# A change to a kernel

A Trainium2 kernel in raw Bass. Each change is traced through the code before it is run; then its result is given, and at the end why.

## The inputs

From the reference program:

~~~python
kernel_name = 'mk_sandwich_d1_jaxref_r8_f96c2a'
~~~

The reference program's inputs, by name, type and shape:

~~~text
L0_attn_x: float32 [1, 2048, 128]
L0_attn_Wq: float32 [128, 128]
L0_attn_bq: float32 [128]
L0_attn_Wk: float32 [128, 128]
L0_attn_bk: float32 [128]
L0_attn_Wv: float32 [128, 128]
L0_attn_bv: float32 [128]
L0_attn_Wo: float32 [128, 128]
L0_attn_bo: float32 [128]
L0_ffn_w1_w: float32 [512, 128]
L0_ffn_w1_s: float32 [512]
L0_ffn_w2_w: float32 [512, 128]
L0_ffn_w2_s: float32 [512]
L0_ffn_h1_w: float32 [512, 512]
L0_ffn_h1_s: float32 [512]
L0_ffn_h2_w: float32 [512, 512]
L0_ffn_h2_s: float32 [512]
L0_ffn_w3_w: float32 [128, 512]
L0_ffn_w3_s: float32 [128]
~~~

## The kernel

This version passes the check below. Parts that the changes do not touch are left out, as marked.

~~~python
import numpy as np
import concourse.bass as bass
from concourse import mybir
from contextlib import ExitStack
T = 2048
C = 128
H = 16
D = C // H
P = 128
HG = 4
G = H // HG
CH = 512
NC = T // CH
TPC = CH // P
F = 512
FT = F // P
PARTS = 3
KR = PARTS * PARTS * D
VW = D + 1
EPS = 1e-5
LOWEST = -3.0e38
ROPE_BASE = 10000.0
COLS = NC * HG * CH
STEPS = sum(TPC * (c + 1) for c in range(NC))
FIRST_STEP = [sum(TPC * (b + 1) for b in range(c)) for c in range(NC)]
FIRST_PIECE = [sum(HG * TPC * (b + 1) for b in range(c)) for c in range(NC)]
PIECES = sum(HG * TPC * (c + 1) for c in range(NC))
RING = 4
NEG_AT = 2
RINGED = PIECES + NC
MAXBANKS = 3
BASE = 1
CUT_CHUNK = 2
LAG = 3
PACE = 24
def steps_of(dg, chunks):
    return [(dg, c, kt, max(0, kt - TPC * c) * P) for c in chunks for kt in range(TPC * (c + 1))]
def piece_at(c, kc, h, qt):
    n = (kc * HG + h) * TPC + qt
    return FIRST_PIECE[c] + c + n + (1 if n >= NEG_AT else 0)
def neg_at(c):
    return FIRST_PIECE[c + 1] + c + 1 + NEG_AT
def neg_passage(grp, c):
    if c < NC - 1:
        return neg_at(c), neg_at(c) % MAXBANKS
    return RINGED + (0 if isinstance(grp, int) and grp == G - 1 else NEG_AT), NEG_AT % MAXBANKS
def passed_before(grp, at):
    if isinstance(grp, int) and grp == 0 and at <= NEG_AT:
        return at
    return RINGED * grp + at - 1
CUT_AT = piece_at(NC - 1, 1, 0, 0)
def passages(dg, first, last):
    every = {piece_at(c, kc, h, qt): (dg, c, h, qt, kc) for c in range(NC) for kc in range(c + 1)
             for h in range(HG) for qt in range(TPC)}
    every.update({neg_at(c): (dg, c) for c in range(NC - 1)})
    every[NEG_AT] = (dg - 1, NC - 1)
    return [every[n] for n in range(first, min(last, RINGED))]
def order(carried, steps, ring, mlp_input=False):
# ... lines 59 to 63 left out
    small, dve_due, sp_due = [], [], []
    exp_end, pv_end, used = {n: 0.0 for n in range(2 * len(carried))}, {}, []
    loaded, negated = {}, {}
    st, pv, at = HG * len(carried), 0, 0
    free = {"o": None if carried else 0.0, "vg": 0.0, "rows": 0.0}
    finished = [(0.0, c) for c in range(CUT_CHUNK - 1)] if mlp_input else []
    def on(engine, item, ready, cost):
        start = max(t[engine], ready)
        t[engine] = start + cost
        lists[engine].append(item)
        return t[engine]
    def dve_task(item, ready):
        kind, dg, c = item
        cost = {"o_norm": 0.5, "vg": 0.4, "a_copy": 0.6, "y_stats": 2.2, "x_stats": 3.2, "x_norm": 1.1,
                "x_copy": 0.6}[kind]
        end = on("dve", item, ready, cost)
        if kind == "vg":
            free["vg"] = end + hop
        elif kind == "o_norm":
            free["o"] = end + hop
            if c < NC - 1:
                finished.append((end + hop, c))
        elif kind == "a_copy":
            small.append((end + hop, ("a_proj", dg, c)))
        elif kind in ("y_stats", "x_stats"):
            lists["pool"].append(("rsqrt", dg, c, 0 if kind == "y_stats" else 1))
            dve_due.append((end + 1.3, ("x_stats" if kind == "y_stats" else "x_norm", dg, c)))
        elif kind == "x_norm":
            small.append((end + hop, ("x_turn", dg, c)))
        elif kind == "x_copy":
            free["rows"] = end + hop
    def dve_catch_up(now):
        while dve_due and min(dve_due)[0] <= max(now, t["dve"]):
            due = min(dve_due)
            dve_due.remove(due)
            dve_task(due[1], due[0])
    if in_loop:
        for c in range(CUT_CHUNK):
            sp_due.append((0.0, ("q", 1, c)))
            loaded["q", 1, c] = 3.0 * (c + 1)
        for c in range(NC):
            if piece_at(NC - 1, c, HG - 1, TPC - 1) < CUT_AT:
                sp_due.append((0.0, ("km", 1, c)))
                loaded["km", 1, c] = 9.0
    while True:
        dve_catch_up(t["pe"])
        if mlp_input and finished and free["rows"] is not None and at == len(ring):
            ready, c = finished.pop(0)
            small.append((max(ready, free["rows"], used[-1] + hop), ("a_turn", 0, c)))
            free["rows"] = None
        found = []
        if small:
            ready, item = min(small)
            found.append((ready, 0, "small", item))
        if at < len(ring):
            ready = used[at - MAXBANKS] + hop if at >= MAXBANKS else 0.0
            if len(ring[at]) == 2:
                found.append((max(ready, negated.get(ring[at], 0.0)), 1, "neg_turn", ring[at]))
            else:
# ... lines 123 to 125 left out
                waiting = sum(u > t["pe"] for u in used[-MAXBANKS:])
                rank = 1 if (waiting < 1 and ahead < PACE) or ahead < PACE - 2 else 4
                found.append((ready, rank, "piece", ring[at]))
        if st < HG * len(steps):
# ... lines 130 to 157 left out
        start, _, kind, item = min(found, key=lambda f: (max(f[0], t["pe"]), f[1]))
# ... lines 159 to 218 left out
FIRST_HALF = steps_of(0, range(CUT_CHUNK))
START = order([], FIRST_HALF, [e for e in passages(0, 0, CUT_AT) if e[0] == 0])
# ... lines 221 to 223 left out
LOOP = order(FIRST_HALF[-LAG:], steps_of(0, range(CUT_CHUNK, NC)) + steps_of(1, range(CUT_CHUNK)),
             passages(0, CUT_AT, RINGED) + passages(1, 0, CUT_AT))
END = order(FIRST_HALF[-LAG:], steps_of(0, range(CUT_CHUNK, NC)), passages(0, CUT_AT, RINGED)
            + [(0, NC - 1)], True)
def attention_mlp_kernel(nc, x_in, wqkv_in, bqkv_in, wo_in, bo_in, w12_in, h1_in, h2_in, w3_in,
                         scales_in, s3_in, ident_in, mask_in, rope_in, ones_in, out_dram):
    f32, bf16 = mybir.dt.float32, mybir.dt.bfloat16
    ALU, ACT, AX = mybir.AluOpType, mybir.ActivationFunctionType, mybir.AxisListType
    parts_dram = nc.dram_tensor("parts_dram", [2, NC, PARTS, D, H * CH], bf16, kind="Internal").ap()
    ctx = ExitStack()
    with ctx:
        def sb(name, shape, dt=f32):
            return ctx.enter_context(nc.sbuf_tensor(name, shape, dt))
        def sem(name):
            return ctx.enter_context(nc.semaphore(name))
        QA = sb("QA", [P, COLS], bf16)
        KM = sb("KM", [P, COLS], bf16)
        KE = sb("KE", [P, COLS], bf16)
        PR = sb("PR", [P, RING, HG, CH])
        VA = sb("VA", [P, G, T // P, HG, VW])
        VG = sb("VG", [P, T // P, HG, VW])
        X = sb("X", [P, T // P, C])
        AT = sb("AT", [P, T // P, C])
        OT = sb("OT", [P, CH])
        work = sb("work", [P, 5632])
        XN = sb("XN", [P, TPC, C])
        XT = sb("XT", [P, CH])
        pieces3 = sb("pieces3", [P, TPC, PARTS, 2 * C], bf16)
        piecesT = sb("piecesT", [P, 2 * PARTS, CH], bf16)
        wqkv = sb("wqkv", [P, 3 * C])
        bqkv = sb("bqkv", [P, 3 * C])
        wo = sb("wo", [P, C])
        bo = sb("bo", [P, C])
        s3 = sb("s3", [P, C])
        scales = sb("scales", [P, 4, FT])
        ident = sb("ident", [P, P])
        identb = sb("identb", [P, P], bf16)
# ... lines 261 to 273 left out
        nhalf = sb("nhalf", [P, TPC])
        yb = sb("yb", [P, TPC, C])
        yn = sb("yn", [P, TPC, C])
        ob = sb("ob", [P, TPC, C])
        silu = sb("silu", [P, 2, CH])
        aT = sb("aT", [P, CH])
        X2T = sb("X2T", [P, T])
        def tile2(at):
            return work[:, at:at + TPC * 2 * C].rearrange("p (j n) -> p j n", j=TPC)
        qk, ra, rb, qr, qres = (tile2(n * TPC * 2 * C) for n in range(5))
        at = 5 * TPC * 2 * C
        xstats = work[:, at:at + 6 * T // P].rearrange("p (t n) -> p t n", n=6)
        xmv = work[:, at + 6 * T // P:at + 8 * T // P].rearrange("p (t n) -> p t n", n=2)
        xvar = work[:, at + 8 * T // P:at + 9 * T // P]
        xrstd = work[:, at + 9 * T // P:at + 10 * T // P]
        xhalf = work[:, at + 10 * T // P:at + 11 * T // P]
        w12 = work[:, 0:2 * F].rearrange("p (a n) -> p a n", a=2)
        h1 = work[:, 2 * F:2 * F + FT * F].rearrange("p (k n) -> p k n", k=FT)
        h2 = work[:, 2 * F + FT * F:2 * F + 2 * FT * F].rearrange("p (k n) -> p k n", k=FT)
        w3 = work[:, 2 * F + 2 * FT * F:].rearrange("p (k n) -> p k n", k=FT)
        hA, hB, hC = PR[:, 0], PR[:, 1], PR[:, 2]
        PS = ctx.enter_context(nc.psum_tensor("PS", [P, 8, CH], f32))
        MAXB, OB, MISC = 4, 7, 6
        def parts_bank(c, j):
            first = 0 if isinstance(c, int) and c == NC - 1 else MISC
            return PS[:, first if j % 2 == 0 else OB, :].bitcast(bf16)[:, 0:2 * PARTS * P]
        x_loaded, w_loaded, c_loaded = sem("x_loaded"), sem("w_loaded"), sem("c_loaded")
        idb_ready = sem("idb_ready")
# ... lines 302 to 308 left out
        lo_ready, pt_turned, pt_copied = sem("lo_ready"), sem("pt_turned"), sem("pt_copied")
# ... lines 310 to 320 left out
        vg_ready, pv_done = sem("vg_ready"), sem("pv_done")
        o_copied, o_turned = sem("o_copied"), sem("o_turned")
        at_ready, a_turned, aT_ready = sem("at_ready"), sem("a_turned"), sem("aT_ready")
        proj_ready, proj_used = sem("proj_ready"), sem("proj_used")
        x2n_ready, x2n_turned = sem("x2n_ready"), sem("x2n_turned")
        x2t_ready = sem("x2t_ready")
        mlp_loaded = sem("mlp_loaded")
        up_ready, silu_done, up_used = sem("up_ready"), sem("silu_done"), sem("up_used")
        g1_in, g1_done, g2_in, g2_done = sem("g1_in"), sem("g1_done"), sem("g2_in"), sem("g2_done")
        y_ready, y_used, o_ready, o_stored = sem("y_ready"), sem("y_used"), sem("o_ready"), sem("o_stored")
        vstep = sem("vstep")
        alone = sem("alone")
        from_base = [xn_turned, qk_ready, pt_copied, qkv_ready, pt_turned, pt_stored, lo_ready, y_used, g2_done, up_used, o_stored] + negs_loaded
        block = ctx.enter_context(nc.Block())
        @block.sync
        def _(sp):
# ... lines 337 to 346 left out
            sp.dma_start(s3[:, :], s3_in.broadcast_to([P, C])).then_inc(c_loaded, 16)
            sp.dma_start(scales[:, :, :].rearrange("p a m -> p (a m)"), scales_in).then_inc(c_loaded, 16)
            sp.wait_ge(q_padded, 1)
            sp.wait_ge(k_padded, 2)
            sp.dma_start(KE[KR:KR + PARTS, :], ones_in).then_inc(ones_loaded, 16)
            def load_q(g, c):
                for a in range(PARTS):
                    q = parts_dram[0, c, a, :, bass.ds(g * HG * CH, HG * CH)]
                    sp.dma_start(QA[a * PARTS * D:(a + 1) * PARTS * D, c * HG * CH:(c + 1) * HG * CH],
                                 q.unsqueeze(0).broadcast_to([PARTS, D, HG * CH])).then_inc(q_loaded[c], 16)
            def load_k(dst, loaded, g, c):
                for a in range(PARTS):
                    k = parts_dram[1, c, :, :, bass.ds(g * HG * CH, HG * CH)]
                    sp.dma_start(dst[a * PARTS * D:(a + 1) * PARTS * D, c * HG * CH:(c + 1) * HG * CH],
                                 k).then_inc(loaded[c], 16)
            def load_negs(g, c):
                sp.wait_ge(ps_used, passed_before(g, neg_passage(g, c)[0]) + 1)
                sp.sem_inc(alone, 1)
                rows = QA[KR:KR + PARTS, c * HG * CH:(c + 1) * HG * CH]
                sp.dma_start(rows.rearrange("p (a s) -> p a s", s=P),
                             mT[0:PARTS * HG * TPC, c, :]).then_inc(negs_loaded[c], 16)
            for c in range(NC):
                sp.wait_ge(pt_copied, TPC * (c + 1) + BASE)
                for i in range(2 * PARTS):
                    sp.dma_start(parts_dram[i // PARTS, c, i % PARTS].rearrange("d (h s) -> h d s", h=H),
                                 piecesT[:, i, :]).then_inc(pt_stored, 16)
                if c == NC - 1:
                    load_negs(0, 0)
# ... lines 375 to 377 left out
                load_k(KE, ke_loaded, 0, c)
            def stretch(g, items):
                for kind, dg, c in items:
                    if kind == "neg":
                        load_negs(g + dg, c)
                    elif kind == "q":
                        sp.wait_ge(st_ready, 2 * (STEPS * (g + dg - 1) + FIRST_STEP[c] + TPC * (c + 1)))
                        sp.sem_inc(alone, 1)
                        load_q(g + dg, c)
                    elif kind == "ke":
                        sp.wait_ge(st_ready, 2 * (STEPS * (g + dg - 1) + FIRST_STEP[NC - 1] + TPC * (c + 1)))
                        sp.sem_inc(alone, 1)
                        load_k(KE, ke_loaded, g + dg, c)
                    elif kind == "km":
                        last = passed_before(g + dg - 1, piece_at(NC - 1, c, HG - 1, TPC - 1))
                        sp.wait_ge(ps_ready, last + 1)
                        sp.sem_inc(alone, 1)
                        load_k(KM, km_loaded, g + dg, c)
            stretch(0, [item for item in START["sp"] if item != ("neg", 0, 0)])
            with sp.Fori(0, G - 1) as g:
                stretch(g, LOOP["sp"])
            stretch(G - 1, [item for item in END["sp"] if item[0] == "neg"])
            sp.dma_start(w12[:, :, :].rearrange("p a n -> p (a n)"), w12_in).then_inc(mlp_loaded, 16)
            sp.dma_start(h1, h1_in.rearrange("(k p) n -> p k n", p=P)).then_inc(mlp_loaded, 16)
            sp.dma_start(h2, h2_in.rearrange("(k p) n -> p k n", p=P)).then_inc(mlp_loaded, 16)
            sp.dma_start(w3, w3_in.rearrange("(k p) n -> p k n", p=P)).then_inc(mlp_loaded, 16)
            with sp.Fori(0, NC) as c:
                sp.wait_ge(o_ready, c + 1)
                sp.dma_start(out_dram[bass.ds(c * CH, CH), :].rearrange("(j p) f -> p j f", p=P),
                             ob[:, :, :]).then_inc(o_stored, 16)
            sp.wait_ge(o_stored, 16 * NC + BASE)
        @block.tensor
        def _(pe):
            pe.wait_ge(w_loaded, 64)
            pe.wait_ge(idb_ready, 1)
            def x_turn(c):
                pe.wait_ge(xn_ready, c + 1)
                for j in range(TPC):
                    last = nc.tensor.transpose(PS[:, MAXB, j * P:(j + 1) * P], XN[:, j, :], ident[:, :])
                last.then_inc(xn_turned, 1)
            def qkv(c):
                pe.wait_ge(xt_ready, c + 1)
                for j in range(TPC):
                    if not isinstance(c, int):
                        pe.wait_ge(qk_ready, TPC * (c - 1) + j + 1 + BASE)
                    nc.tensor.matmul(PS[:, j, 0:3 * C], XT[:, j * P:(j + 1) * P], wqkv[:, :],
                                     start=True, stop=True).then_inc(qkv_ready, 1)
            def parts_turn(c, j):
                pe.wait_ge(lo_ready, TPC * c + j + 1 + BASE)
# ... lines 427 to 442 left out
            def ring_free(grp, at):
                if at >= MAXBANKS:
                    pe.wait_ge(ps_used, passed_before(grp, at - MAXBANKS) + 1)
                elif not (isinstance(grp, int) and grp == 0):
                    pe.wait_ge(ps_used, passed_before(grp, 0))
            def stretch(g, items):
                for item in items:
                    kind, c = item[0], item[2]
# ... lines 451 to 453 left out
                    elif kind == "piece":
# ... lines 455 to 463 left out
                        nc.tensor.matmul(PS[:, MAXB + at % MAXBANKS, 0:width], QA[:, q0:q0 + P],
                                         KM[:, k0:k0 + width], start=True, stop=True).then_inc(ps_ready, 1)
                    elif kind == "neg_turn":
                        pe.wait_ge(neg_ready, NC * grp + c + 1)
# ... lines 468 to 488 left out
                    elif kind == "pv":
# ... lines 490 to 493 left out
                        else:
                            pe.wait_ge(exp_done, 2 * (STEPS * grp + step + 1))
                        if kt == 0 and c == 0:
                            pe.wait_ge(vg_ready, grp + 1)
# ... lines 498 to 511 left out
                    elif kind == "a_turn":
                        if c == 0:
                            pe.wait_ge(ps_used, passed_before(G - 1, RINGED) + 1)
                        else:
                            pe.wait_ge(x2t_ready, c)
                        a_turn(c)
                    elif kind == "a_proj":
# ... lines 519 to 521 left out
            def a_turn(c):
                pe.wait_ge(at_ready, NC * (G - 1) + c + 1)
                for j in range(TPC):
                    last = nc.tensor.transpose(PS[:, MISC, j * P:(j + 1) * P], AT[:, TPC * c + j, :], ident[:, :])
                last.then_inc(a_turned, 1)
            def a_proj(c):
                pe.wait_ge(aT_ready, c + 1)
                pe.wait_ge(c_loaded, 80)
                for j in range(TPC):
                    last = nc.tensor.matmul(PS[:, MISC, j * P:(j + 1) * P], aT[:, j * P:(j + 1) * P],
                                            wo[:, :], start=True, stop=True)
                last.then_inc(proj_ready, 1)
            def x2_turn(c, bank):
                pe.wait_ge(x2n_ready, c + 1)
                for j in range(TPC):
                    last = nc.tensor.transpose(PS[:, bank, j * P:(j + 1) * P], yn[:, j, :], ident[:, :])
                last.then_inc(x2n_turned, 1)
            stretch(0, START["pe"])
            with pe.Fori(0, G - 1) as g:
                stretch(g, LOOP["pe"])
            stretch(G - 1, END["pe"])
            def up(c, m):
                if m >= 2:
                    pe.wait_ge(up_used, FT * c + m - 1 + BASE)
                else:
                    pe.wait_ge(g2_done, FT * c + BASE)
                for a in range(2):
                    last = nc.tensor.matmul(PS[:, 2 * (m % 2) + a, :], w12[:, a, m * P:(m + 1) * P],
                                            X2T[:, bass.ds(c * CH, CH)], start=True, stop=True)
                last.then_inc(up_ready, 1)
            def hidden1(c, k):
                pe.wait_ge(up_used, FT * c + k + 1 + BASE)
                for m in range(FT):
                    last = nc.tensor.matmul(PS[:, 4 + m, :], h1[:, k, m * P:(m + 1) * P], hA[:, k, :],
                                            start=(k == 0), stop=(k == FT - 1))
                    if k == FT - 1:
                        last.then_inc(g1_in, 1)
            def hidden2_down(c):
                for k in range(FT):
                    pe.wait_ge(g1_done, FT * c + k + 1)
                    for m in range(FT):
                        last = nc.tensor.matmul(PS[:, m, :], h2[:, k, m * P:(m + 1) * P], hB[:, k, :],
                                                start=(k == 0), stop=(k == FT - 1))
                        if k == FT - 1:
                            last.then_inc(g2_in, 1)
                for k in range(FT):
                    pe.wait_ge(g2_done, FT * c + k + 1 + BASE)
                    for j in range(TPC):
                        last = nc.tensor.matmul(PS[:, 4 + j, 0:C], hC[:, k, j * P:(j + 1) * P], w3[:, k, :],
                                                start=(k == 0), stop=(k == FT - 1))
                last.then_inc(y_ready, 1)
            pe.wait_ge(x2t_ready, NC - 1)
            a_turn(NC - 1)
            pe.wait_ge(mlp_loaded, 64)
            up(0, 0)
            a_proj(NC - 1)
            for m in range(1, FT):
                up(0, m)
            pe.wait_ge(proj_used, NC)
            for k in range(FT):
                hidden1(0, k)
                if k == FT - 2:
                    pe.wait_ge(up_used, FT + BASE)
                    x2_turn(NC - 1, 0)
            pe.wait_ge(x2t_ready, NC)
            hidden2_down(0)
            with pe.Fori(0, NC - 1) as last_c:
                c = last_c + 1
                for m in range(FT):
                    up(c, m)
                pe.wait_ge(y_used, c + BASE)
                for k in range(FT):
# ... lines 594 to 596 left out
        def _(act):
            def x_copy(c):
                act.wait_ge(xn_turned, c + 1 + BASE)
                if not isinstance(c, int):
                    act.wait_ge(qkv_ready, TPC * c + BASE)
                nc.scalar.activation(XT[:, :], PS[:, MAXB, :], ACT.Copy).then_inc(xt_ready, 1)
            def parts(c):
                act.wait_ge(pt_turned, TPC * c + BASE)
                for j in range(TPC):
                    act.wait_ge(qr_ready, TPC * c + j + 1)
                    nc.scalar.activation(pieces3[:, j, 0, :], qr[:, j, :], ACT.Copy).then_inc(hi_ready, 1)
                for j in range(TPC):
                    act.wait_ge(res_ready, TPC * c + j + 1)
                    nc.scalar.activation(pieces3[:, j, 1, :], qres[:, j, :], ACT.Copy).then_inc(mid_ready, 1)
                act.wait_ge(pt_stored, 96 * c + BASE)
                for j in range(TPC):
                    act.wait_ge(pt_turned, TPC * c + j + 1 + BASE)
                    nc.scalar.activation(piecesT[:, :, j * P:(j + 1) * P],
                                         parts_bank(c, j).rearrange("p (i s) -> p i s", s=P), ACT.Copy).then_inc(pt_copied, 1)
            x_copy(0)
            with act.Fori(0, NC - 1) as c:
                x_copy(c + 1)
                parts(c)
            parts(NC - 1)
            def stretch(g, items):
                for item in items:
                    c, grp = item[2], g + item[1]
                    if item[0] == "exp":
                        _, _, _, kt, off, pr = item
                        step = FIRST_STEP[c] + kt
                        if pr == 0 and not (isinstance(grp, int) and grp == 0 and step < RING):
                            act.wait_ge(pv_done, STEPS * grp + step - RING + 1)
                        act.wait_ge(st_ready, 2 * (STEPS * grp + step) + pr + 1)
                        nc.scalar.activation(PR[:, step % RING, 2 * pr:2 * pr + 2, off:CH],
                                             PS[:, 2 * pr:2 * pr + 2, off:CH], ACT.Exp).then_inc(exp_done, 1)
                    else:
                        act.wait_ge(pv_done, STEPS * grp + FIRST_STEP[c] + TPC * (c + 1))
                        if not (isinstance(grp, int) and grp == 0 and c == 0):
                            act.wait_ge(o_turned, NC * grp + c)
                        nc.scalar.activation(OT[:, :], PS[:, OB, :], ACT.Copy).then_inc(o_copied, 1)
            stretch(0, START["act"])
            with act.Fori(0, G - 1) as g:
                stretch(g, LOOP["act"])
            stretch(G - 1, END["act"])
            with act.Fori(0, NC) as c:
                for m in range(FT):
                    act.wait_ge(up_ready, FT * c + m + 1)
                    if m >= 2:
                        act.wait_ge(up_used, FT * c + m - 1 + BASE)
                    else:
                        act.wait_ge(up_used, FT * c + BASE)
                    nc.scalar.activation(silu[:, m % 2, :], PS[:, 2 * (m % 2), :], ACT.Silu,
                                         scale=scales[:, 0, m:m + 1]).then_inc(silu_done, 1)
                for m in range(FT):
                    act.wait_ge(g1_in, FT * c + m + 1)
                    nc.scalar.activation(hB[:, m, :], PS[:, 4 + m, :], ACT.Gelu,
                                         scale=scales[:, 2, m:m + 1]).then_inc(g1_done, 1)
                for m in range(FT):
                    act.wait_ge(g2_in, FT * c + m + 1)
                    nc.scalar.activation(hC[:, m, :], PS[:, m, :], ACT.Gelu,
                                         scale=scales[:, 3, m:m + 1]).then_inc(g2_done, 1)
        @block.gpsimd
        def _(pool):
# ... lines 660 to 666 left out
            def rsqrt(n):
                pool.wait_ge(var_ready, n)
                nc.gpsimd.tensor_tensor(rstd[:, :], var[:, :], nhalf[:, :], ALU.pow).then_inc(rstd_ready, 1)
# ... lines 670 to 677 left out
            def low_parts(c):
                for j in range(TPC):
                    pool.wait_ge(mid_ready, TPC * c + j + 1)
                    nc.gpsimd.tensor_tensor(pieces3[:, j, 2, :], qres[:, j, :], pieces3[:, j, 1, :],
                                            ALU.subtract).then_inc(lo_ready, 1)
            pool.wait_ge(xvar_ready, 1)
            nc.gpsimd.tensor_tensor(xrstd[:, 0:TPC], xvar[:, 0:TPC], xhalf[:, 0:TPC], ALU.pow).then_inc(xrstd_ready, 1)
# ... lines 685 to 687 left out
            with pool.Fori(0, NC) as c:
                turned(c)
                low_parts(c)
            def stretch(g, items):
                for item in items:
                    c, grp = item[2], g + item[1]
                    if item[0] == "rsqrt":
                        rsqrt(2 * c + item[3] + 1)
                    else:
                        _, _, _, kt, off = item
                        step = FIRST_STEP[c] + kt
                        pool.wait_ge(exp_done, 2 * (STEPS * grp + step + 1))
                        pool.sem_inc(alone, 1)
                        diag = PR[:, step % RING, :, off:off + P]
                        nc.gpsimd.affine_select(out=diag, in_=diag, compare_op=ALU.is_ge, fill=0.0, base=0,
                                                pattern=[[0, HG], [1, P]],
                                                channel_multiplier=-1).then_inc(masked, 1)
# ... lines 705 to 713 left out
        def _(dve):
            count, base = [0], [0]
            def link(ins):
                count[0] += 1
                ins.then_inc(vstep, 1)
                dve.wait_ge(vstep, base[0] + count[0])
            def norm_stats(src):
# ... lines 721 to 727 left out
                nc.vector.tensor_scalar(var[:, :], mv[:, :, 1], EPS, None, ALU.add).then_inc(var_ready, 1)
            def normed(dst, src, j):
                return nc.vector.tensor_scalar(dst, src, mv[:, j, 0:1], rstd[:, j:j + 1],
                                               ALU.subtract, ALU.mult)
            nc.vector.memset(QA[P // 2:P, :], 0.0)
            nc.vector.memset(KE[P // 2:P, 0:COLS // 2], 0.0).then_inc(q_padded, 1)
            nc.vector.memset(VA[:, :, :, :, D:VW].rearrange("p g t h v -> p (g t h) v"), 1.0)
            dve.wait_ge(w_loaded, 64)
# ... lines 736 to 784 left out
            def residues(c):
                dve.wait_ge(lo_ready, TPC * c + BASE)
                for j in range(TPC):
                    dve.wait_ge(hi_ready, TPC * c + j + 1)
                    nc.vector.tensor_tensor(qres[:, j, :], qr[:, j, :], pieces3[:, j, 0, :],
                                            ALU.subtract).then_inc(res_ready, 1)
            x_normed(0)
            dve.wait_ge(xrstd_ready, 2)
# ... lines 793 to 799 left out
            dve.wait_ge(c_loaded, 80)
            def stretch(g, items, links):
                base[0], count[0] = links, 0
                for item in items:
                    kind, c = item[0], item[2]
                    grp = g + item[1]
                    if kind == "piece":
                        _, _, _, h, qt, kc = item
                        at = piece_at(c, kc, h, qt)
                        row = h * TPC + qt
                        dve.wait_ge(ps_ready, passed_before(grp, at) + 1)
                        if kc < c:
                            nc.vector.tensor_reduce(mpart[:, row, kc:kc + 1], PS[:, MAXB + at % MAXBANKS, :], AX.X,
                                                    ALU.max).then_inc(ps_used, 1)
                        else:
                            dve.sem_inc(alone, 1)
                            width = (qt + 1) * P
                            nc.vector.tensor_tensor_reduce(junk[:, qt, 0:width], PS[:, MAXB + at % MAXBANKS, 0:width],
                                                           mask[:, CH - width:CH], 1.0, LOWEST, ALU.add, ALU.max,
                                                           mpart[:, row, kc:kc + 1]).then_inc(ps_used, 1)
                    elif kind == "o_clear":
                        dve.wait_ge(pt_copied, NC * TPC + BASE)
                        nc.vector.memset(PS[:, OB, :], 0.0).then_inc(o_clear, 1)
                    elif kind == "neg_split":
                        dve.wait_ge(ps_used, passed_before(grp, piece_at(c, c, HG - 1, TPC - 1)) + 1)
                        hi, mid, lo = (mneg[:, a * HG * TPC:(a + 1) * HG * TPC] for a in range(PARTS))
                        link(nc.vector.tensor_reduce(mx[:, :], mpart[:, :, 0:c + 1], AX.X, ALU.max))
                        link(nc.vector.tensor_scalar(hi, mx[:, :], -1.0, None, ALU.mult))
                        link(nc.vector.scalar_tensor_tensor(out=mres[:, :], in0=mx[:, :], scalar=-1.0, in1=hi,
                                                            op0=ALU.mult, op1=ALU.subtract))
                        link(nc.vector.tensor_copy(mid, mres[:, :]))
                        nc.vector.tensor_tensor(lo, mres[:, :], mid, ALU.subtract).then_inc(neg_ready, 1)
                    elif kind == "neg_copy":
                        at, bank = neg_passage(grp, c)
                        dve.wait_ge(ps_ready, passed_before(grp, at) + 1)
                        dve.wait_ge(negs_loaded[c], 16 * grp + BASE)
                        nc.vector.tensor_copy(mT[0:PARTS * HG * TPC, c, :],
                                              PS[0:PARTS * HG * TPC, MAXB + bank, :].bitcast(bf16)[:, 0:P]
                                              ).then_inc(ps_used, 1)
                    elif kind == "vg":
                        copy_values(grp)
                    elif kind == "o_norm":
                        dve.wait_ge(o_turned, NC * grp + c + 1)
                        o = PS[:, OB, :].rearrange("p (j h v) -> p j h v", j=TPC, h=HG)
                        r = rec[:, :].rearrange("p (j h v) -> p j h v", j=TPC, h=HG)
                        link(nc.vector.reciprocal(r, o[:, :, :, D:VW]))
                        dst = AT[:, TPC * c:TPC * (c + 1), bass.ds(grp * HG * D, HG * D)]
                        nc.vector.tensor_tensor(dst.rearrange("p j (h d) -> p j h d", d=D), o[:, :, :, 0:D],
                                                r.broadcast_to([P, TPC, HG, D]), ALU.mult).then_inc(at_ready, 1)
                    elif kind == "a_copy":
                        a_copy(c)
                    elif kind == "y_stats":
                        y_stats(c)
                    elif kind == "x_stats":
                        x_stats(c)
                    elif kind == "x_norm":
                        x_norm(c)
                    elif kind == "x_copy":
                        x2_copy(c, MISC)
            def a_copy(c):
                dve.wait_ge(a_turned, c + 1)
                nc.vector.tensor_copy(aT[:, :], PS[:, MISC, :]).then_inc(aT_ready, 1)
            def y_stats(c):
                dve.wait_ge(proj_ready, c + 1)
                y = PS[:, MISC, :].rearrange("p (j f) -> p j f", j=TPC)
                bias = bo[:, :].unsqueeze(1).broadcast_to([P, TPC, C])
                nc.vector.tensor_tensor(yb[:, :, :], y, bias, ALU.add).then_inc(proj_used, 1)
                dve.wait_ge(proj_used, c + 1)
                norm_stats(lambda j: yb[:, j, :])
            def x_stats(c):
                dve.wait_ge(rstd_ready, 2 * c + 1)
                if c > 0:
                    dve.wait_ge(x2n_turned, c)
                for j in range(TPC):
                    last = normed(yn[:, j, :], yb[:, j, :], j)
                link(last)
                xc = X[:, TPC * c:TPC * (c + 1), :]
                link(nc.vector.tensor_tensor(xc, xc, yn[:, :, :], ALU.add))
                norm_stats(lambda j: X[:, TPC * c + j, :])
            def x_norm(c):
                dve.wait_ge(rstd_ready, 2 * c + 2)
                for j in range(TPC):
                    last = normed(yn[:, j, :], X[:, TPC * c + j, :], j)
                last.then_inc(x2n_ready, 1)
            def x2_copy(c, bank):
                dve.wait_ge(x2n_turned, c + 1)
                nc.vector.tensor_copy(X2T[:, c * CH:(c + 1) * CH], PS[:, bank, :]).then_inc(x2t_ready, 1)
            def copy_values(grp):
                if not (isinstance(grp, int) and grp == 0):
                    dve.wait_ge(pv_done, STEPS * grp)
                vg = VA[:, bass.ds(grp, 1), :, :, :].rearrange("p g t h v -> p (g t h v)")
                nc.vector.tensor_copy(VG[:, :, :, :].rearrange("p t h v -> p (t h v)"), vg).then_inc(vg_ready, 1)
            def links_in(items):
                return sum({"neg_split": 4, "o_norm": 1}.get(item[0], 0) for item in items)
            copy_values(0)
            first_links = count[0]
            before, per = first_links + links_in(START["dve"]), links_in(LOOP["dve"])
            stretch(0, START["dve"], first_links)
            with dve.Fori(0, G - 1) as g:
                stretch(g, LOOP["dve"], before + per * g)
            stretch(G - 1, END["dve"], before + per * (G - 1))
            def gated(c, m):
                dve.wait_ge(silu_done, FT * c + m + 1)
                nc.vector.scalar_tensor_tensor(out=hA[:, m, :], in0=PS[:, 2 * (m % 2) + 1, :],
                                               scalar=scales[:, 1, m:m + 1], in1=silu[:, m % 2, :],
                                               op0=ALU.mult, op1=ALU.mult).then_inc(up_used, 1)
            def out_stats(c):
                dve.wait_ge(y_ready, c + 1)
                nc.vector.tensor_tensor(yb[:, :, :], PS[:, 4:8, 0:C],
                                        s3[:, :].unsqueeze(1).broadcast_to([P, TPC, C]),
                                        ALU.mult).then_inc(y_used, 1)
                dve.wait_ge(y_used, c + 1 + BASE)
                norm_stats(lambda j: yb[:, j, :])
            def out(c):
                dve.wait_ge(rstd_ready, 2 * NC + c + 1)
                for j in range(TPC):
                    last = normed(yn[:, j, :], yb[:, j, :], j)
                link(last)
                dve.wait_ge(o_stored, 16 * c + BASE)
                nc.vector.tensor_tensor(ob[:, :, :], X[:, bass.ds(TPC * c, TPC), :], yn[:, :, :],
                                        ALU.add).then_inc(o_ready, 1)
            a_copy(NC - 1)
            gated(0, 0)
            y_stats(NC - 1)
            gated(0, 1)
            x_stats(NC - 1)
            gated(0, 2)
            gated(0, 3)
            x_norm(NC - 1)
            x2_copy(NC - 1, 0)
            out_stats(0)
            start, LINKS_M = base[0] + count[0], 3
            with dve.Fori(0, NC - 1) as last_c:
                base[0], count[0] = start + LINKS_M * last_c, 0
                c = last_c + 1
                gated(c, 0)
                gated(c, 1)
                out(last_c)
                gated(c, 2)
                gated(c, 3)
                out_stats(c)
                assert count[0] == LINKS_M
            base[0], count[0] = start + LINKS_M * (NC - 1), 0
            out(NC - 1)
def rope_tables():
    inv_freq = (1.0 / np.float32(ROPE_BASE) ** (np.arange(0, D, 2, dtype=np.float32) / D)).astype(np.float32)
    freqs = (np.arange(T, dtype=np.float32)[:, None] * inv_freq[None, :]).astype(np.float64)
    scale = 1.0 / np.sqrt(D)
    tables = np.stack([np.stack([f(freqs) * scale, f(freqs)], 1) for f in (np.cos, np.sin)], 1)
    tables = tables.reshape(T // P, P, 4 * D // 2).transpose(1, 0, 2)
    return np.ascontiguousarray(tables.reshape(P, -1), dtype=np.float32)
def kernel(L0_attn_x, L0_attn_Wq, L0_attn_bq, L0_attn_Wk, L0_attn_bk, L0_attn_Wv, L0_attn_bv, L0_attn_Wo,
# ... lines 952 to 956 left out
    def lay(a):
        return np.ascontiguousarray(a)
    def columns(s):
        return np.asarray(s).reshape(FT, P).T
# ... lines 961 to 980 left out
    args = [nc.dram_tensor(f"in_{n}", a.shape, mybir.dt.from_np(a.dtype), kind="ExternalInput").ap()
            for n, a in arrays.items()]
    out = nc.dram_tensor("out_y", (T, C), mybir.dt.float32, kind="ExternalOutput").ap()
# ... lines 984 to 987 left out
~~~

## The check

Each version is built for the chip and then run in the instruction-level simulator with its race detector on. The run must end, and the outputs must be finite and agree with the reference within bounds. A version can fail by a data race, a semaphore race, a deadlock, NaN or inf, wrong values, a read of memory that it has not written, or a refusal by the build. The simulator fills memory that was never written with NaN and refuses most reads of bytes that still belong to an earlier tile.

## Change 1, to the kernel above

~~~diff
--- before.py
+++ after.py
@@ -26,6 +26,8 @@
 FIRST_PIECE = [sum(HG * TPC * (b + 1) for b in range(c)) for c in range(NC)]
 PIECES = sum(HG * TPC * (c + 1) for c in range(NC))
 RING = 4
+SPLITS = 2 + 2 * FT
+PAIRS = [(0, 0), (1, 0), (0, 1)]
 NEG_AT = 2
 RINGED = PIECES + NC
 MAXBANKS = 3
@@ -75,7 +77,7 @@
     def dve_task(item, ready):
         kind, dg, c = item
         cost = {"o_norm": 0.5, "vg": 0.4, "a_copy": 0.6, "y_stats": 2.2, "x_stats": 3.2, "x_norm": 1.1,
-                "x_copy": 0.6}[kind]
+                "x_copy": 1.3, "split": 1.3}[kind]
         end = on("dve", item, ready, cost)
         if kind == "vg":
             free["vg"] = end + hop
@@ -105,8 +107,12 @@
             if piece_at(NC - 1, c, HG - 1, TPC - 1) < CUT_AT:
                 sp_due.append((0.0, ("km", 1, c)))
                 loaded["km", 1, c] = 9.0
+    splits = list(range(SPLITS)) if mlp_input else []
     while True:
         dve_catch_up(t["pe"])
+        if splits and at == len(ring):
+            dve_due += [(t["pe"] + 2.8 * n, ("split", 0, n)) for n in splits]
+            splits = []
         if mlp_input and finished and free["rows"] is not None and at == len(ring):
             ready, c = finished.pop(0)
             small.append((max(ready, free["rows"], used[-1] + hop), ("a_turn", 0, c)))
@@ -227,19 +233,15 @@
             + [(0, NC - 1)], True)
 def attention_mlp_kernel(nc, x_in, wqkv_in, bqkv_in, wo_in, bo_in, w12_in, h1_in, h2_in, w3_in,
                          scales_in, s3_in, ident_in, mask_in, rope_in, ones_in, out_dram):
-    f32, bf16 = mybir.dt.float32, mybir.dt.bfloat16
+    f32, bf16, f32r = mybir.dt.float32, mybir.dt.bfloat16, mybir.dt.float32r
     ALU, ACT, AX = mybir.AluOpType, mybir.ActivationFunctionType, mybir.AxisListType
     parts_dram = nc.dram_tensor("parts_dram", [2, NC, PARTS, D, H * CH], bf16, kind="Internal").ap()
     ctx = ExitStack()
     with ctx:
-        def sb(name, shape, dt=f32):
-            return ctx.enter_context(nc.sbuf_tensor(name, shape, dt))
+        def sb(name, shape, dt=f32, within=ctx):
+            return within.enter_context(nc.sbuf_tensor(name, shape, dt))
         def sem(name):
             return ctx.enter_context(nc.semaphore(name))
-        QA = sb("QA", [P, COLS], bf16)
-        KM = sb("KM", [P, COLS], bf16)
-        KE = sb("KE", [P, COLS], bf16)
-        PR = sb("PR", [P, RING, HG, CH])
         VA = sb("VA", [P, G, T // P, HG, VW])
         VG = sb("VG", [P, T // P, HG, VW])
         X = sb("X", [P, T // P, C])
@@ -248,8 +250,6 @@
         work = sb("work", [P, 5632])
         XN = sb("XN", [P, TPC, C])
         XT = sb("XT", [P, CH])
-        pieces3 = sb("pieces3", [P, TPC, PARTS, 2 * C], bf16)
-        piecesT = sb("piecesT", [P, 2 * PARTS, CH], bf16)
         wqkv = sb("wqkv", [P, 3 * C])
         bqkv = sb("bqkv", [P, 3 * C])
         wo = sb("wo", [P, C])
@@ -277,7 +277,25 @@
         ob = sb("ob", [P, TPC, C])
         silu = sb("silu", [P, 2, CH])
         aT = sb("aT", [P, CH])
-        X2T = sb("X2T", [P, T])
+        w12_parts = [sb(f"w12_{n}", [P, 2, F], f32r) for n in ("high", "low")]
+        h1_parts = [sb(f"h1_{n}", [P, FT, F], f32r) for n in ("high", "low")]
+        X2T_high = sb("X2T_high", [P, T], f32r)
+        early = ctx.enter_context(ExitStack())
+        pieces3 = sb("pieces3", [P, TPC, PARTS, 2 * C], bf16, early)
+        piecesT = sb("piecesT", [P, 2 * PARTS, CH], bf16, early)
+        early.close()
+        X2T_low = sb("X2T_low", [P, T], f32r)
+        attention = ctx.enter_context(ExitStack())
+        KM = sb("KM", [P, COLS], bf16, attention)
+        PR = sb("PR", [P, RING, HG, CH], f32, attention)
+        QA = sb("QA", [P, COLS], bf16, attention)
+        KE = sb("KE", [P, COLS], bf16, attention)
+        attention.close()
+        h2_parts = [sb(f"h2_{n}", [P, FT, F], f32r) for n in ("high", "low")]
+        hA_parts = [sb(f"hA_{n}", [P, FT, CH], f32r) for n in ("high", "low")]
+        hB_parts = [sb(f"hB_{n}", [P, FT, CH], f32r) for n in ("high", "low")]
+        hC = sb("hC", [P, FT, CH])
+        whole = sb("whole", [P, 4, CH])
         def tile2(at):
             return work[:, at:at + TPC * 2 * C].rearrange("p (j n) -> p j n", j=TPC)
         qk, ra, rb, qr, qres = (tile2(n * TPC * 2 * C) for n in range(5))
@@ -291,7 +309,6 @@
         h1 = work[:, 2 * F:2 * F + FT * F].rearrange("p (k n) -> p k n", k=FT)
         h2 = work[:, 2 * F + FT * F:2 * F + 2 * FT * F].rearrange("p (k n) -> p k n", k=FT)
         w3 = work[:, 2 * F + 2 * FT * F:].rearrange("p (k n) -> p k n", k=FT)
-        hA, hB, hC = PR[:, 0], PR[:, 1], PR[:, 2]
         PS = ctx.enter_context(nc.psum_tensor("PS", [P, 8, CH], f32))
         MAXB, OB, MISC = 4, 7, 6
         def parts_bank(c, j):
@@ -324,9 +341,12 @@
         proj_ready, proj_used = sem("proj_ready"), sem("proj_used")
         x2n_ready, x2n_turned = sem("x2n_ready"), sem("x2n_turned")
         x2t_ready = sem("x2t_ready")
-        mlp_loaded = sem("mlp_loaded")
+        mlp_loaded, w_split = sem("mlp_loaded"), sem("w_split")
+        hA_high, hA_low = sem("hA_high"), sem("hA_low")
+        hB_whole = sem("hB_whole")
+        hB_high, hB_low = sem("hB_high"), sem("hB_low")
         up_ready, silu_done, up_used = sem("up_ready"), sem("silu_done"), sem("up_used")
-        g1_in, g1_done, g2_in, g2_done = sem("g1_in"), sem("g1_done"), sem("g2_in"), sem("g2_done")
+        g1_in, g2_in, g2_done = sem("g1_in"), sem("g2_in"), sem("g2_done")
         y_ready, y_used, o_ready, o_stored = sem("y_ready"), sem("y_used"), sem("o_ready"), sem("o_stored")
         vstep = sem("vstep")
         alone = sem("alone")
@@ -396,11 +416,11 @@
             stretch(0, [item for item in START["sp"] if item != ("neg", 0, 0)])
             with sp.Fori(0, G - 1) as g:
                 stretch(g, LOOP["sp"])
-            stretch(G - 1, [item for item in END["sp"] if item[0] == "neg"])
             sp.dma_start(w12[:, :, :].rearrange("p a n -> p (a n)"), w12_in).then_inc(mlp_loaded, 16)
             sp.dma_start(h1, h1_in.rearrange("(k p) n -> p k n", p=P)).then_inc(mlp_loaded, 16)
             sp.dma_start(h2, h2_in.rearrange("(k p) n -> p k n", p=P)).then_inc(mlp_loaded, 16)
             sp.dma_start(w3, w3_in.rearrange("(k p) n -> p k n", p=P)).then_inc(mlp_loaded, 16)
+            stretch(G - 1, [item for item in END["sp"] if item[0] == "neg"])
             with sp.Fori(0, NC) as c:
                 sp.wait_ge(o_ready, c + 1)
                 sp.dma_start(out_dram[bass.ds(c * CH, CH), :].rearrange("(j p) f -> p j f", p=P),
@@ -545,25 +565,30 @@
                     pe.wait_ge(up_used, FT * c + m - 1 + BASE)
                 else:
                     pe.wait_ge(g2_done, FT * c + BASE)
+                cols = bass.ds(c * CH, CH)
                 for a in range(2):
-                    last = nc.tensor.matmul(PS[:, 2 * (m % 2) + a, :], w12[:, a, m * P:(m + 1) * P],
-                                            X2T[:, bass.ds(c * CH, CH)], start=True, stop=True)
+                    for n, (w, x) in enumerate(PAIRS):
+                        last = nc.tensor.matmul(PS[:, 2 * (m % 2) + a, :], w12_parts[w][:, a, m * P:(m + 1) * P],
+                                                (X2T_high, X2T_low)[x][:, cols], start=(n == 0),
+                                                stop=(n == len(PAIRS) - 1))
                 last.then_inc(up_ready, 1)
+            def hidden(c, k, weights, inputs, banks, low_ready, done):
+                for n, (w, x) in enumerate(PAIRS):
+                    if x == 1:
+                        pe.wait_ge(low_ready, FT * c + k + 1)
+                    for m in range(FT):
+                        last = nc.tensor.matmul(PS[:, banks + m, :], weights[w][:, k, m * P:(m + 1) * P],
+                                                inputs[x][:, k, :], start=(k == 0 and n == 0),
+                                                stop=(k == FT - 1 and n == len(PAIRS) - 1))
+                        if k == FT - 1 and n == len(PAIRS) - 1:
+                            last.then_inc(done, 1)
             def hidden1(c, k):
-                pe.wait_ge(up_used, FT * c + k + 1 + BASE)
-                for m in range(FT):
-                    last = nc.tensor.matmul(PS[:, 4 + m, :], h1[:, k, m * P:(m + 1) * P], hA[:, k, :],
-                                            start=(k == 0), stop=(k == FT - 1))
-                    if k == FT - 1:
-                        last.then_inc(g1_in, 1)
+                pe.wait_ge(hA_high, FT * c + k + 1)
+                hidden(c, k, h1_parts, hA_parts, 4, hA_low, g1_in)
             def hidden2_down(c):
                 for k in range(FT):
-                    pe.wait_ge(g1_done, FT * c + k + 1)
-                    for m in range(FT):
-                        last = nc.tensor.matmul(PS[:, m, :], h2[:, k, m * P:(m + 1) * P], hB[:, k, :],
-                                                start=(k == 0), stop=(k == FT - 1))
-                        if k == FT - 1:
-                            last.then_inc(g2_in, 1)
+                    pe.wait_ge(hB_high, FT * c + k + 1)
+                    hidden(c, k, h2_parts, hB_parts, 0, hB_low, g2_in)
                 for k in range(FT):
                     pe.wait_ge(g2_done, FT * c + k + 1 + BASE)
                     for j in range(TPC):
@@ -572,7 +597,7 @@
                 last.then_inc(y_ready, 1)
             pe.wait_ge(x2t_ready, NC - 1)
             a_turn(NC - 1)
-            pe.wait_ge(mlp_loaded, 64)
+            pe.wait_ge(w_split, SPLITS)
             up(0, 0)
             a_proj(NC - 1)
             for m in range(1, FT):
@@ -584,6 +609,7 @@
                     pe.wait_ge(up_used, FT + BASE)
                     x2_turn(NC - 1, 0)
             pe.wait_ge(x2t_ready, NC)
+            pe.wait_ge(mlp_loaded, 64)
             hidden2_down(0)
             with pe.Fori(0, NC - 1) as last_c:
                 c = last_c + 1
@@ -639,18 +665,27 @@
                 stretch(g, LOOP["act"])
             stretch(G - 1, END["act"])
             with act.Fori(0, NC) as c:
-                for m in range(FT):
-                    act.wait_ge(up_ready, FT * c + m + 1)
-                    if m >= 2:
-                        act.wait_ge(up_used, FT * c + m - 1 + BASE)
-                    else:
-                        act.wait_ge(up_used, FT * c + BASE)
-                    nc.scalar.activation(silu[:, m % 2, :], PS[:, 2 * (m % 2), :], ACT.Silu,
-                                         scale=scales[:, 0, m:m + 1]).then_inc(silu_done, 1)
+                for step in range(FT + 1):
+                    m = step
+                    if m < FT:
+                        act.wait_ge(up_ready, FT * c + m + 1)
+                        if m >= 2:
+                            act.wait_ge(up_used, FT * c + m - 1 + BASE)
+                        else:
+                            act.wait_ge(up_used, FT * c + BASE)
+                        nc.scalar.activation(silu[:, m % 2, :], PS[:, 2 * (m % 2), :], ACT.Silu,
+                                             scale=scales[:, 0, m:m + 1]).then_inc(silu_done, 1)
+                    m = step - 1
+                    if m >= 0:
+                        act.wait_ge(up_used, FT * c + m + 1 + BASE)
+                        nc.scalar.activation(hA_parts[0][:, m, :], whole[:, m, :], ACT.Copy).then_inc(hA_high, 1)
                 for m in range(FT):
                     act.wait_ge(g1_in, FT * c + m + 1)
-                    nc.scalar.activation(hB[:, m, :], PS[:, 4 + m, :], ACT.Gelu,
-                                         scale=scales[:, 2, m:m + 1]).then_inc(g1_done, 1)
+                    if m == 0:
+                        act.wait_ge(hA_low, FT * (c + 1))
+                    for dst, done in ((hB_parts[0], hB_high), (whole, hB_whole)):
+                        nc.scalar.activation(dst[:, m, :], PS[:, 4 + m, :], ACT.Gelu,
+                                             scale=scales[:, 2, m:m + 1]).then_inc(done, 1)
                 for m in range(FT):
                     act.wait_ge(g2_in, FT * c + m + 1)
                     nc.scalar.activation(hC[:, m, :], PS[:, m, :], ACT.Gelu,
@@ -856,6 +891,8 @@
                         x_norm(c)
                     elif kind == "x_copy":
                         x2_copy(c, MISC)
+                    elif kind == "split":
+                        split(c)
             def a_copy(c):
                 dve.wait_ge(a_turned, c + 1)
                 nc.vector.tensor_copy(aT[:, :], PS[:, MISC, :]).then_inc(aT_ready, 1)
@@ -883,7 +920,17 @@
                 last.then_inc(x2n_ready, 1)
             def x2_copy(c, bank):
                 dve.wait_ge(x2n_turned, c + 1)
-                nc.vector.tensor_copy(X2T[:, c * CH:(c + 1) * CH], PS[:, bank, :]).then_inc(x2t_ready, 1)
+                cols = slice(c * CH, (c + 1) * CH)
+                link(nc.vector.tensor_copy(X2T_high[:, cols], PS[:, bank, :]))
+                nc.vector.tensor_tensor(X2T_low[:, cols], PS[:, bank, :], X2T_high[:, cols],
+                                        ALU.subtract).then_inc(x2t_ready, 1)
+            def split(n):
+                dve.wait_ge(mlp_loaded, 64)
+                parts, k = ((w12_parts, n) if n < 2 else (h1_parts, n - 2) if n < 2 + FT else (h2_parts, n - 2 - FT))
+                high, low = (part[:, k, :] for part in parts)
+                part = work[:, n * F:(n + 1) * F]
+                link(nc.vector.tensor_copy(high, part))
+                nc.vector.tensor_tensor(low, part, high, ALU.subtract).then_inc(w_split, 1)
             def copy_values(grp):
                 if not (isinstance(grp, int) and grp == 0):
                     dve.wait_ge(pv_done, STEPS * grp)
@@ -900,9 +947,20 @@
             stretch(G - 1, END["dve"], before + per * (G - 1))
             def gated(c, m):
                 dve.wait_ge(silu_done, FT * c + m + 1)
-                nc.vector.scalar_tensor_tensor(out=hA[:, m, :], in0=PS[:, 2 * (m % 2) + 1, :],
+                if m == 0 and not isinstance(c, int):
+                    dve.wait_ge(hB_low, FT * c)
+                nc.vector.scalar_tensor_tensor(out=whole[:, m, :], in0=PS[:, 2 * (m % 2) + 1, :],
                                                scalar=scales[:, 1, m:m + 1], in1=silu[:, m % 2, :],
                                                op0=ALU.mult, op1=ALU.mult).then_inc(up_used, 1)
+            def hA_rest(c, m):
+                dve.wait_ge(hA_high, FT * c + m + 1)
+                nc.vector.tensor_tensor(hA_parts[1][:, m, :], whole[:, m, :], hA_parts[0][:, m, :],
+                                        ALU.subtract).then_inc(hA_low, 1)
+            def hB_rest(c):
+                for m in range(FT):
+                    dve.wait_ge(hB_whole, FT * c + m + 1)
+                    nc.vector.tensor_tensor(hB_parts[1][:, m, :], whole[:, m, :], hB_parts[0][:, m, :],
+                                            ALU.subtract).then_inc(hB_low, 1)
             def out_stats(c):
                 dve.wait_ge(y_ready, c + 1)
                 nc.vector.tensor_tensor(yb[:, :, :], PS[:, 4:8, 0:C],
@@ -921,12 +979,17 @@
             a_copy(NC - 1)
             gated(0, 0)
             y_stats(NC - 1)
+            hA_rest(0, 0)
             gated(0, 1)
             x_stats(NC - 1)
             gated(0, 2)
+            hA_rest(0, 1)
             gated(0, 3)
+            hA_rest(0, 2)
+            hA_rest(0, 3)
             x_norm(NC - 1)
             x2_copy(NC - 1, 0)
+            hB_rest(0)
             out_stats(0)
             start, LINKS_M = base[0] + count[0], 3
             with dve.Fori(0, NC - 1) as last_c:
@@ -934,9 +997,14 @@
                 c = last_c + 1
                 gated(c, 0)
                 gated(c, 1)
+                hA_rest(c, 0)
+                gated(c, 2)
+                hA_rest(c, 1)
+                gated(c, 3)
+                hA_rest(c, 2)
+                hA_rest(c, 3)
                 out(last_c)
-                gated(c, 2)
-                gated(c, 3)
+                hB_rest(c)
                 out_stats(c)
                 assert count[0] == LINKS_M
             base[0], count[0] = start + LINKS_M * (NC - 1), 0
~~~

### Trace

1. Diff inventory, in order.
- Constants `SPLITS = 10` and `PAIRS` are added. The scheduler costs gain `"split"`, and ten splits enter `dve_due` once `at == len(ring)`.
- The buffer layout is redone. `early` holds `pieces3` and `piecesT` and closes at once, then comes `X2T_low`. `attention` holds `KM, PR, QA, KE` and closes, then come `h2_parts, hA_parts, hB_parts, hC, whole`. `w12_parts`, `h1_parts` and `X2T_high` are new.
- Semaphores `w_split, hA_high, hA_low, hB_whole, hB_high, hB_low` are added and `g1_done` is removed.
- On SP, the four MLP weight loads move ahead of END's "neg" loads.
- On PE, `up` and `hidden` use three f32r products per term.
- On ACT, SiLU is interleaved with `hA_high` copies, and Gelu is written twice.
- On DVE, `split`, `hA_rest`, `hB_rest` and a two-part `x2_copy` are added, and the order is changed.

2. Layout, late overlay. KM is 8192 bf16 columns, 16384 B. PR is 4*4*512*4 = 32768 B. QA and KE are 16384 B each. After `attention.close()`, a LIFO allocator reuses from KM's start. `h2_parts` takes 2*8192 = 16384 B, exactly KM. `hA_parts` plus `hB_parts` take 32768 B, exactly PR. `hC` plus `whole` take 16384 B, exactly QA. The new total of 65536 B is below 81920 B, so KE is left alone.

3. Does `split` overwrite KM while pieces still read it? Splits are queued only when `at == len(ring)`, and END's ring ends with `(0, NC - 1)`, whose `neg_copy` waits on `ps_ready` past the last piece. The piece items themselves wait on `ps_ready` on DVE. PE matmuls complete in program order per the Trainium skill's "TensorE: Matmul & The Clock Gate". The list emission is left out, but the printed insertion point puts splits behind the pieces.

4. Do `hA_high` copies overwrite PR under a live PV matmul? ACT reaches them after `up_ready`, and PE issues `up` after all of END. The same chain (`silu_done`) protects QA before `whole` is written. These two overlays are ordered.

5. Layout, early overlay. `pieces3` is 4*3*256*2 = 6144 B. `piecesT` is 6*512*2 = 6144 B. With base B, pieces3 is [B, B+6144) and piecesT is [B+6144, B+12288). After `early.close()`, `X2T_low` is 2048*4 = 8192 B, so [B, B+8192). KM is therefore allocated at B+8192, and occupies [B+8192, B+24576).

6. Question: does KM share bytes with `piecesT`? The range [B+8192, B+12288) belongs to both: 4096 B. In piecesT this is byte 2048 onward, which is `piecesT[:, 2:6, :]`. In KM it is columns 0..2047, exactly chunk 0, since `HG * CH = 2048`. Unlike the late overlay, the sizes do not match here: X2T_low is 4096 B shorter than what was freed.

7. Are the two live together? `piecesT` is rewritten for every chunk: `parts(c)` writes `piecesT[:, :, j * P:(j + 1) * P]` for c = 0..3, after `act.wait_ge(pt_stored, 96 * c + BASE)`. Its other waits are `pt_turned`, `qr_ready`, `res_ready`. None names `km_loaded`.
KM chunk 0 of group 0 has to be loaded before chunk 0's pieces. The group 0 loads sit in SP's `for c in range(NC)` loop, whose lines 375 to 377 are left out. The bound follows from printed lines: at c = 3 that loop calls `load_negs(0, 0)`, which waits on `ps_used` for passage `neg_at(0) = 16 + 1 + 2 = 19`. Chunk 0's 16 pieces precede it, and they read KM chunk 0. So if SP loads KM it must have issued that load by the end of iteration 2; otherwise SP would wait on itself.

8. Hand run of the loop. Iteration 0 waits `pt_copied >= 5`, stores six slices, and loads chunk 0. Iterations 1 and 2 wait 9 and 13. Through iteration 2 nothing has waited for `pt_copied >= 17`, the last four copies. ACT's `parts(3)` waits `pt_stored >= 289`, which SP's stores of iteration 2 meet, and those stores do not signal completion of a KM load issued after them. So a DMA into KM's columns 0..2047 and ACT's writes of `piecesT[:, 2:6, :]`, which go on through chunk 3, have no edge that covers all of these writes. Whichever lands last destroys the other.

9. Could PE supply an order? `pt_turned` comes from `parts_turn(3, j)`, whose visible wait is `lo_ready`; the rest is left out. Pieces and their KM use come in `stretch(0, START["pe"])`. Ordering the load before ACT's write would not rescue it either: the later write would replace keys that the pieces then read. piecesT also needs reading by the stores into `parts_dram`, so clobbering that way damages keys or queries.
The padding of KM suffers likewise: piecesT spans all 128 partitions, and `KM[:, k0:k0 + width]` reads all 128.

10. Can the allocator avoid the overlap? A tensor's space is released on leaving its context, and the change relies on that. A different placement policy could put KM elsewhere; no printed line shows one. The plain stack reading gives the overlap.

11. The remaining places. `split(n)` reads `work[:, n*512:(n+1)*512]`: n = 0..1 is w12, 2..5 h1, 6..9 h2, matching the views. It waits `mlp_loaded >= 64`, and PE waits `w_split >= 10` before `up(0, 0)`. Space cannot be totalled, since lines 261 to 273 are left out.

12. Link counts: splits and x_copy links occur only in END, after which `start = base[0] + count[0]`. In the loop, `out` has one link and `out_stats` goes through `norm_stats`, part hidden; neither grew, so 3 still stands.

13. MLP handshakes. `gated(c, 0)` waits `hB_low >= 4c` before reusing `whole`. Gelu waits `hA_low >= 4(c+1)` before overwriting it. PE waits `hA_high`, `hA_low`, `hB_high`, `hB_low` at `FT * c + k + 1`. `hB_whole` is signalled after `hB_high` on ACT's in-order queue, so `hB_rest` reads finished data.
For c = 0, DVE does `gated(0, 0)`, `y_stats`, `hA_rest(0, 0)`, `gated(0, 1)`. ACT's copy of hA 0 comes after SiLU 1, which needs `up(0, 1)`, issued after `a_proj(3)`, which of DVE needs only the earlier `a_copy`. No cycle appears.

14. Weighing. The late overlays and the MLP waits hold. The early overlay does not: 4096 B of KM chunk 0 coincide with `piecesT`, which ACT keeps writing through chunk 3 while SP fills KM. This arises in the first phase, before any MLP work. The forecast is a data race found there; wrong keys would follow if it were not reported. The doubt lies in the allocator's placement and the left-out SP lines.

Verdict before the run: it fails with a data race (chance of passing: 22 in 100).

### Result

The version failed with a data race.

~~~text
RaceCondition: Single-core race (core 0)
WRITE(KM) without proper synchronization with prior op WRITE(piecesT) which is Activation instruction #24, but this WRITE is only synchronized with Activation instructions through #14. The current op is SDMA packets on HWDGE queue of SP (qSPDynamicHW) engines 0,1,2,3,4,5,6,7,8,9,10,11 (#20 on engine 0).
Prior Instruction I-3264 : ACT Activation wait:S[pt_turned]>=R[Activation_tmp_3238] out=[dt.bfloat16@piecesT_set:[[3072, 128], [512, 6], [1, 128]]] in=[dt.bfloat16@PS_set+6144:[[8192, 128], [1, 768]], 0, 1, 0] func=ActivationFunctionType.Copy  update:S[pt_copied]++1
Current Instruction I-91 :  SP DMACopy out=[dt.bfloat16@KM_set:[[8192, 24], [1, 2048]]] in=[dt.bfloat16@parts_dram_set+786432:[[8192, 24], [1, 2048]]] queue=qSPDynamicHW mode=Copy oob_is_err=True cce_op=AluOpType.bypass single_packet=False ant_dge_precooked=True  update:S[km_loaded0]+=16
~~~

## Trying a fix

Steps 5 to 8 found this overlap. Counted from `x_copy(0)` as #1, Activation #24 is chunk 1's first `piecesT` copy, so `km_loaded0` races earlier than step 8's chunk 3. `X2T_low` leaves 4096 freed bytes to KM; `silu` fills exactly those, keeping KM first for step 2.

~~~diff
--- before.py
+++ after.py
@@ -276,5 +276,4 @@
         yn = sb("yn", [P, TPC, C])
         ob = sb("ob", [P, TPC, C])
-        silu = sb("silu", [P, 2, CH])
         aT = sb("aT", [P, CH])
         w12_parts = [sb(f"w12_{n}", [P, 2, F], f32r) for n in ("high", "low")]
@@ -286,4 +285,5 @@
         early.close()
         X2T_low = sb("X2T_low", [P, T], f32r)
+        silu = sb("silu", [P, 2, CH])
         attention = ctx.enter_context(ExitStack())
         KM = sb("KM", [P, COLS], bf16, attention)
~~~

`X2T_low` and `silu` take 8192 + 4096 = 12288 bytes, all that `early` freed, so KM starts past `piecesT`. The total stays the same. `silu` now shares bytes with `piecesT`, but it is first written after `up_ready`, long after the stores that the K loads likely wait for. The late overlays keep their sizes. What remains is a fault that this early race hid, in the left-out split emission or in the f32r products. Chance of passing: 77 in 100.

The patched version passed the check.

The patched version passed, which bears out that the remainder behind `X2T_low` was the fault; it was not run on a chip. The patch cures it with separate bytes, adds no wait and gives nothing up. `aT` and `ob`, 2048 B each, could likely fill the gap as well. The forecast's "likely wait for" rests on left-out lines; the wait on `up_ready` before the SiLU write to `silu` is printed.

## Why change 1 failed

Tensors that reuse one another's bytes need an order between the accesses that meet there, unless both only read. ACT's `act.wait_ge(pt_stored, 96 * c + BASE)` waits for stores out of `piecesT`; at chunk 1 it says nothing of the load into `KM`, which SP issues after those stores. Before the change, all these tensors stayed open in `ctx`, so each had its own space and no such order was needed.

A chip would be harmed too: ACT refills those bytes through the last chunk, while pieces still need the keys.

The trace in hindsight. Steps 5 to 8 decided it: the shared bytes and the missing edge. Step 8 places the pair at chunk 3; the reported one comes earlier, at chunk 1, j = 0, against the load issued after the chunk 0 wait. Step 7's bound "by the end of iteration 2" was sound but loose.

Step 12 is false: "splits and x_copy links occur only in END". `x2_copy(NC - 1, 0)` adds a link after END, still before `start = base[0] + count[0]`, so the conclusion stands.

The failing run settles step 10's allocator doubt and confirms an early KM load; the patched version's pass agrees. Steps 3, 7 and 9 leaned on left-out lines.

To carry over. When buffers are closed early so that later ones reuse their bytes, add up freed and reused sizes in allocation order, and see which later buffers land in the freed bytes, the remainder included. Each of them needs its accesses ordered against the closed buffer's, or bytes of its own.
